# Window-table reads per four tiles on the sync and vector engines, and the order of the vector engine's work in the attention loop

A Trainium2 kernel in raw Bass, reviewed for correctness before it was run.

## The reference

~~~python
import numpy as np
import jax
import jax.numpy as jnp
def _softmax(x, axis=-1):
    return jax.nn.softmax(x, axis=axis)
def _gelu(x):
    return jax.nn.gelu(x, approximate=True)
def _silu(x):
    return jax.nn.silu(x)
def _sigmoid(x):
    return jax.nn.sigmoid(x)
def _layernorm(x, axis=-1, eps=1e-05):
    m = jnp.mean(x, axis=axis, keepdims=True)
    v = jnp.var(x, axis=axis, keepdims=True)
    return (x - m) / jnp.sqrt(v + eps)
def _scatter_add(tgt, idx, src, axis=0):
    return tgt.at[idx].add(src)
def _segment_sum(src, seg, n):
    return jax.ops.segment_sum(src, seg, n)
kernel_name = 'mk_gnn_resnorm_d2_gnn_r32_086d25'
def setup_inputs(seed: int=0):
    np.random.seed(seed)
    _w = jnp.asarray
    def _rec_inputs():
        import jax
        import jax.numpy as jnp
        _gk = jax.random.key(seed)
        x = -0.0001126 + 1 * jax.random.normal(jax.random.fold_in(_gk, 1), (3125, 256), jnp.float32)
        _s = jax.random.randint(jax.random.fold_in(_gk, 2), (25000,), 0, 3125, jnp.int32)
        _d = jax.random.randint(jax.random.fold_in(_gk, 3), (25000,), 0, 3125, jnp.int32)
        _loop = jnp.arange(3125, dtype=jnp.int32)
        src = jnp.concatenate([_s, _d, _loop])
        dst = jnp.concatenate([_d, _s, _loop])
        _o = jnp.argsort(dst, stable=True)
        src = src[_o]
        dst = dst[_o]
        edge_attr_32 = jax.random.uniform(jax.random.fold_in(_gk, 11), (53125, 32), jnp.float32, 0.0, 1)
        edge_type_3 = jax.random.randint(jax.random.fold_in(_gk, 13), (53125,), 0, 3, jnp.int32)
        return (x, src, dst, edge_attr_32, edge_type_3)
    x, src, dst, edge_attr_32, edge_type_3 = _rec_inputs()
    def _L0_gnn_setup():
        import jax, jax.numpy as jnp
        import numpy as np
        import math
        N = 30000
        E = 18750
        IN_DIM = 256
        HID = 64
        EMB = 64
        HEADS = 4
        EPS = 1e-05
        def _glorot(key, shape):
            fan_in, fan_out = (shape[0], shape[1])
            lim = math.sqrt(6.0 / (fan_in + fan_out))
            return jax.random.uniform(key, shape, jnp.float32, -lim, lim)
        def transformer_conv(x, edge_index, wq, bq, wk, bk, wv, bv, ws, bs, heads, out_ch):
            n = x.shape[0]
            q = (x @ wq + bq).reshape(n, heads, out_ch)
            k = (x @ wk + bk).reshape(n, heads, out_ch)
            v = (x @ wv + bv).reshape(n, heads, out_ch)
            src, dst = (edge_index[0], edge_index[1])
            qi, kj, vj = (q[dst], k[src], v[src])
            alpha = jnp.sum(qi * kj, axis=-1) / math.sqrt(out_ch)
            amax = jax.lax.stop_gradient(jax.ops.segment_max(alpha, dst, num_segments=n))
            ex = jnp.exp(alpha - amax[dst])
            denom = jax.ops.segment_sum(ex, dst, num_segments=n)
            alpha = ex / denom[dst]
            out = jax.ops.segment_sum(vj * alpha[..., None], dst, num_segments=n)
            out = out.reshape(n, heads * out_ch)
            return out + x @ ws + bs
        def batch_norm(x, gamma, beta):
            mean = jnp.mean(x, axis=0)
            var = jnp.mean(jnp.square(x - mean), axis=0)
            return (x - mean) * jax.lax.rsqrt(var + EPS) * gamma + beta
        def leaky_relu(x):
            return jnp.where(x >= 0, x, 0.1 * x)
        key = jax.random.key(seed)
        ks = jax.random.split(key, 24)
        inp = {'x': jax.random.normal(ks[0], (N, IN_DIM), jnp.float32), 'edge_index': jax.random.randint(ks[1], (2, E), 0, N, jnp.int64)}
        w1 = HID * HEADS
        inp.update({'w1q': _glorot(ks[2], (IN_DIM, w1)), 'b1q': jnp.zeros((w1,), jnp.float32), 'w1k': _glorot(ks[3], (IN_DIM, w1)), 'b1k': jnp.zeros((w1,), jnp.float32), 'w1v': _glorot(ks[4], (IN_DIM, w1)), 'b1v': jnp.zeros((w1,), jnp.float32), 'w1s': _glorot(ks[5], (IN_DIM, w1)), 'b1s': jnp.zeros((w1,), jnp.float32), 'g1': jnp.ones((w1,), jnp.float32), 'be1': jnp.zeros((w1,), jnp.float32)})
        w2 = EMB * HEADS
        inp.update({'w2q': _glorot(ks[6], (w1, w2)), 'b2q': jnp.zeros((w2,), jnp.float32), 'w2k': _glorot(ks[7], (w1, w2)), 'b2k': jnp.zeros((w2,), jnp.float32), 'w2v': _glorot(ks[8], (w1, w2)), 'b2v': jnp.zeros((w2,), jnp.float32), 'w2s': _glorot(ks[9], (w1, w2)), 'b2s': jnp.zeros((w2,), jnp.float32), 'g2': jnp.ones((w2,), jnp.float32), 'be2': jnp.zeros((w2,), jnp.float32)})
        return inp
    _L0_gnn_all = _L0_gnn_setup()
    _L0_gnn_in = {k: v for k, v in _L0_gnn_all.items() if k in ('w1q', 'b1q', 'w1k', 'b1k', 'w1v', 'b1v', 'w1s', 'b1s', 'g1', 'be1', 'w2q', 'b2q', 'w2k', 'b2k', 'w2v', 'b2v', 'w2s', 'b2s', 'g2', 'be2')}
    del _L0_gnn_all
    def _L1_gnn_setup():
        import jax, jax.numpy as jnp
        import numpy as np
        N_NODES = 50000
        N_EDGES = 25000
        D = 256
        N_REL = 3
        N_LAYERS = 3
        N_DISTS = 32
        def _rgcn_layer(x, src, dst, edge_type, edge_attr, W, root, bias, nn_w, nn_b):
            n = x.shape[0]
            edge_w = edge_attr @ nn_w.T + nn_b
            msg = jax.nn.relu(x[src] * edge_w)
            out = x @ root + bias
            for r in range(N_REL):
                mask = edge_type == r
                m = jnp.where(mask[:, None], msg, 0.0)
                s = jax.ops.segment_sum(m, dst, num_segments=n)
                cnt = jax.ops.segment_sum(mask.astype(x.dtype), dst, num_segments=n)
                mean = s / jnp.maximum(cnt, 1.0)[:, None]
                out = out + mean @ W[r]
            return out
        key = jax.random.key(seed)
        ks = jax.random.split(key, 10)
        x = jax.random.normal(ks[0], (N_NODES, D), dtype=jnp.float32)
        edge_index = jax.random.randint(ks[1], (2, N_EDGES), 0, N_NODES)
        edge_type = jax.random.randint(ks[2], (N_EDGES,), 0, N_REL)
        edge_attr = jax.random.uniform(ks[3], (N_EDGES, N_DISTS), dtype=jnp.float32)
        W = jax.random.normal(ks[4], (N_LAYERS, N_REL, D, D), dtype=jnp.float32) * (1.0 / np.sqrt(D))
        root = jax.random.normal(ks[5], (N_LAYERS, D, D), dtype=jnp.float32) * (1.0 / np.sqrt(D))
        bias = jnp.zeros((N_LAYERS, D), dtype=jnp.float32)
        nn_w = jax.random.normal(ks[6], (D, N_DISTS), dtype=jnp.float32) * (1.0 / np.sqrt(N_DISTS))
        nn_b = jnp.zeros((D,), dtype=jnp.float32)
        return {'x': x, 'edge_index': edge_index, 'edge_type': edge_type, 'edge_attr': edge_attr, 'W': W, 'root': root, 'bias': bias, 'nn_w': nn_w, 'nn_b': nn_b}
    _L1_gnn_all = _L1_gnn_setup()
    _L1_gnn_in = {k: v for k, v in _L1_gnn_all.items() if k in ('W', 'root', 'bias', 'nn_w', 'nn_b')}
    del _L1_gnn_all
    return {'x': x, 'src': src, 'dst': dst, 'edge_attr_32': edge_attr_32, 'edge_type_3': edge_type_3, 'L0_gnn_w1q': _L0_gnn_in['w1q'], 'L0_gnn_b1q': _L0_gnn_in['b1q'], 'L0_gnn_w1k': _L0_gnn_in['w1k'], 'L0_gnn_b1k': _L0_gnn_in['b1k'], 'L0_gnn_w1v': _L0_gnn_in['w1v'], 'L0_gnn_b1v': _L0_gnn_in['b1v'], 'L0_gnn_w1s': _L0_gnn_in['w1s'], 'L0_gnn_b1s': _L0_gnn_in['b1s'], 'L0_gnn_g1': _L0_gnn_in['g1'], 'L0_gnn_be1': _L0_gnn_in['be1'], 'L0_gnn_w2q': _L0_gnn_in['w2q'], 'L0_gnn_b2q': _L0_gnn_in['b2q'], 'L0_gnn_w2k': _L0_gnn_in['w2k'], 'L0_gnn_b2k': _L0_gnn_in['b2k'], 'L0_gnn_w2v': _L0_gnn_in['w2v'], 'L0_gnn_b2v': _L0_gnn_in['b2v'], 'L0_gnn_w2s': _L0_gnn_in['w2s'], 'L0_gnn_b2s': _L0_gnn_in['b2s'], 'L0_gnn_g2': _L0_gnn_in['g2'], 'L0_gnn_be2': _L0_gnn_in['be2'], 'L1_gnn_W': _L1_gnn_in['W'], 'L1_gnn_root': _L1_gnn_in['root'], 'L1_gnn_bias': _L1_gnn_in['bias'], 'L1_gnn_nn_w': _L1_gnn_in['nn_w'], 'L1_gnn_nn_b': _L1_gnn_in['nn_b']}
def reference(x, src, dst, edge_attr_32, edge_type_3, L0_gnn_w1q, L0_gnn_b1q, L0_gnn_w1k, L0_gnn_b1k, L0_gnn_w1v, L0_gnn_b1v, L0_gnn_w1s, L0_gnn_b1s, L0_gnn_g1, L0_gnn_be1, L0_gnn_w2q, L0_gnn_b2q, L0_gnn_w2k, L0_gnn_b2k, L0_gnn_w2v, L0_gnn_b2v, L0_gnn_w2s, L0_gnn_b2s, L0_gnn_g2, L0_gnn_be2, L1_gnn_W, L1_gnn_root, L1_gnn_bias, L1_gnn_nn_w, L1_gnn_nn_b):
    import jax
    import jax.numpy as jnp
    def _L0_gnn_ref(x, edge_index, w1q, b1q, w1k, b1k, w1v, b1v, w1s, b1s, g1, be1, w2q, b2q, w2k, b2k, w2v, b2v, w2s, b2s, g2, be2):
        import jax, jax.numpy as jnp
        import numpy as np
        import math
        N = 30000
        E = 18750
        IN_DIM = 256
        HID = 64
        EMB = 64
        HEADS = 4
        EPS = 1e-05
        def _glorot(key, shape):
            fan_in, fan_out = (shape[0], shape[1])
            lim = math.sqrt(6.0 / (fan_in + fan_out))
            return jax.random.uniform(key, shape, jnp.float32, -lim, lim)
        def transformer_conv(x, edge_index, wq, bq, wk, bk, wv, bv, ws, bs, heads, out_ch):
            n = x.shape[0]
            q = (x @ wq + bq).reshape(n, heads, out_ch)
            k = (x @ wk + bk).reshape(n, heads, out_ch)
            v = (x @ wv + bv).reshape(n, heads, out_ch)
            src, dst = (edge_index[0], edge_index[1])
            qi, kj, vj = (q[dst], k[src], v[src])
            alpha = jnp.sum(qi * kj, axis=-1) / math.sqrt(out_ch)
            amax = jax.lax.stop_gradient(jax.ops.segment_max(alpha, dst, num_segments=n))
            ex = jnp.exp(alpha - amax[dst])
            denom = jax.ops.segment_sum(ex, dst, num_segments=n)
            alpha = ex / denom[dst]
            out = jax.ops.segment_sum(vj * alpha[..., None], dst, num_segments=n)
            out = out.reshape(n, heads * out_ch)
            return out + x @ ws + bs
        def batch_norm(x, gamma, beta):
            mean = jnp.mean(x, axis=0)
            var = jnp.mean(jnp.square(x - mean), axis=0)
            return (x - mean) * jax.lax.rsqrt(var + EPS) * gamma + beta
        def leaky_relu(x):
            return jnp.where(x >= 0, x, 0.1 * x)
        h = transformer_conv(x, edge_index, w1q, b1q, w1k, b1k, w1v, b1v, w1s, b1s, HEADS, HID)
        h = leaky_relu(batch_norm(h, g1, be1))
        h = transformer_conv(h, edge_index, w2q, b2q, w2k, b2k, w2v, b2v, w2s, b2s, HEADS, EMB)
        h = leaky_relu(batch_norm(h, g2, be2))
        return h
    def _L1_gnn_ref(x, edge_index, edge_type, edge_attr, W, root, bias, nn_w, nn_b):
        import jax, jax.numpy as jnp
        import numpy as np
        N_NODES = 50000
        N_EDGES = 25000
        D = 256
        N_REL = 3
        N_LAYERS = 3
        N_DISTS = 32
        def _rgcn_layer(x, src, dst, edge_type, edge_attr, W, root, bias, nn_w, nn_b):
            n = x.shape[0]
            edge_w = edge_attr @ nn_w.T + nn_b
            msg = jax.nn.relu(x[src] * edge_w)
            out = x @ root + bias
            for r in range(N_REL):
                mask = edge_type == r
                m = jnp.where(mask[:, None], msg, 0.0)
                s = jax.ops.segment_sum(m, dst, num_segments=n)
                cnt = jax.ops.segment_sum(mask.astype(x.dtype), dst, num_segments=n)
                mean = s / jnp.maximum(cnt, 1.0)[:, None]
                out = out + mean @ W[r]
            return out
        src, dst = (edge_index[0], edge_index[1])
        h = x
        for l in range(N_LAYERS):
            h = _rgcn_layer(h, src, dst, edge_type, edge_attr, W[l], root[l], bias[l], nn_w, nn_b)
        return h
    edge_index = jnp.stack([src, dst])
    x = _layernorm(x + _L0_gnn_ref(x, edge_index, L0_gnn_w1q, L0_gnn_b1q, L0_gnn_w1k, L0_gnn_b1k, L0_gnn_w1v, L0_gnn_b1v, L0_gnn_w1s, L0_gnn_b1s, L0_gnn_g1, L0_gnn_be1, L0_gnn_w2q, L0_gnn_b2q, L0_gnn_w2k, L0_gnn_b2k, L0_gnn_w2v, L0_gnn_b2v, L0_gnn_w2s, L0_gnn_b2s, L0_gnn_g2, L0_gnn_be2), axis=-1)
    x = _layernorm(x + _L1_gnn_ref(x, edge_index, edge_type_3, edge_attr_32, L1_gnn_W, L1_gnn_root, L1_gnn_bias, L1_gnn_nn_w, L1_gnn_nn_b), axis=-1)
    return x
_drawn_inputs = setup_inputs
def setup_inputs(seed=0):
    import zlib
    import numpy as np
    out = dict(_drawn_inputs(seed))
    spreads = {'L0_gnn_b1q': (0.0, 0.471),
     'L0_gnn_b1k': (0.0, 0.8),
     'L0_gnn_b1v': (0.0, 0.8),
     'L0_gnn_b1s': (0.0, 0.8),
     'L0_gnn_g1': (1.0, 0.2),
     'L0_gnn_be1': (0.0, 0.1),
     'L0_gnn_b2q': (0.0, 0.8),
     'L0_gnn_b2k': (0.0, 0.8),
     'L0_gnn_b2v': (0.0, 0.8),
     'L0_gnn_b2s': (0.0, 0.8),
     'L0_gnn_g2': (1.0, 0.2),
     'L0_gnn_be2': (0.0, 0.1),
     'L1_gnn_bias': (0.0, 0.1),
     'L1_gnn_nn_b': (0.0, 0.1)}
    factors = {}
    for name, (base, spread) in spreads.items():
        noise = np.random.default_rng([zlib.crc32(name.encode()), seed]).standard_normal(out[name].shape)
        drawn = base * np.exp(spread * noise) if base else spread * noise
        out[name] = jnp.asarray(drawn.astype(out[name].dtype))
    for name, factor in factors.items():
        out[name] = (out[name] * factor).astype(out[name].dtype)
    return out
~~~

## The kernel before

This version passed the check below.

Parts that the change does not touch are left out, as marked.

~~~python
from contextlib import ExitStack
import concourse.bass as bass
from concourse import mybir
ALU = mybir.AluOpType
ACT = mybir.ActivationFunctionType
AX = mybir.AxisListType
F32 = mybir.dt.float32
BF16 = mybir.dt.bfloat16
I32 = mybir.dt.int32
P = 128
N, D = 3125, 256
E = 53125
HEADS, HD = 4, 64
VW = HD + 1
ND = 32
NREL = 3
W = 32
NW = -(-N // W)
NT = -(-N // P)
WPT = P // W
NWP = NT * WPT
NP = NT * P
NTAIL = N - (NT - 1) * P
T = (E + NW * (P - 1)) // P
U = 8
TU = 2 * U
Q = 4
QUADS = TU // Q
RL = 4
TRIPS = T // TU
PAIRS = T // 2
EP, EJ = 125, 425
CG = 5
G = EJ // CG
GU = 5
GTRIPS = G // GU
REC = 36
C_SRC, C_DL, C_SEG = ND, ND + 1, ND + 2
SEG = NREL * W
KVW = D + HEADS * VW
UC = 64
NUC = T // UC
NB = -(-NP // 512)
EPS = 1e-5
SCALE = HD ** -0.5
MASKED, RESTART, KEEP = 1e30, 1e29, -1e30
assert EP * EJ == E and T == TRIPS * TU and G == GTRIPS * GU and NWP > NW and T % P == 0
class Count:
    def __init__(self, sem):
        self.sem, self.n = sem, 0
    def inc(self, instruction, by=1):
        instruction.then_inc(self.sem, by)
        self.n += by
        return self.n
def live(trip, u, lag):
    return not isinstance(trip, int) or 0 <= trip * U + u - lag < PAIRS
def run_steps(eng, lag, step):
# ... lines 58 to 62 left out
    for u in range(lag):
        step(TRIPS, u)
def tile_of(trip, u, lag):
    return trip * U + (u - lag), (u - lag) % U, trip if u >= lag else trip - 1
def quads_before(trip, u):
# ... lines 68 to 71 left out
def build(nc, a, out):
    ctx = ExitStack()
    with ctx:
        def sb(name, shape, dt):
            return ctx.enter_context(nc.sbuf_tensor(name, shape, dt))
        def sem(name):
            return ctx.enter_context(nc.semaphore(name))
        def dram(name, shape, dt=F32):
            return nc.dram_tensor(name, shape, dt, kind="Internal").ap()
# ... lines 81 to 112 left out
        REGION = 2 * NP + NWP * P + NWP * VW
# ... lines 114 to 188 left out
        msg = ring_space(2 * 2 * D).rearrange("p (s f) -> p s f", s=2)
        ntop = sb("ntop", [P, TU], F32)
        rden = sb("rden", [P, NWP], F32)
        stats = sb("stats", [P, 2, NB, 6], F32)
# ... lines 193 to 199 left out
        bank = [ctx.enter_context(nc.psum_tensor(f"bank{i}", [P, 512], F32)) for i in range(8)]
# ... lines 201 to 226 left out
        s_gate = sem("s_gate")
        s_gatev = sem("s_gatev")
        s_q = [sem(f"s_q{i}") for i in range(RL)]
        s_dlb = [sem(f"s_dlb{i}") for i in range(2)]
        s_mask = sem("s_mask")
        s_ktp, s_kt, s_sc, s_old, s_top = (sem(n) for n in ("s_ktp", "s_kt", "s_sc", "s_old", "s_top"))
        s_e, s_ep, s_es, s_o, s_acc = (sem(n) for n in ("s_e", "s_ep", "s_es", "s_o", "s_acc"))
        s_tr = sem("s_tr")
        s_add = sem("s_add")
# ... lines 236 to 248 left out
        def event(name):
            if name not in events:
                events[name] = sem("e_" + name)
            return events[name]
        ROWSTEPS = 8
        NPROJ = [NT + 2 * 2 * NB + NT, 2 * 2 * NB + NT]
        LAG_S, LAG_WT, LAG_O, LAG_ACC = 1, 2, 3, 4
        LAG_SUM, LAG_RACC = 1, 2
        STEPD = 4
        def gpsimd_program(g):
            def step(ins):
                return pool_n.inc(ins)
            step(g.memset(ident[:, :], 0.0))
            step(g.memset(before[:, :], 1.0))
# ... lines 263 to 265 left out
            step(g.memset(zeros_b[:, :], 0.0))
            step(g.memset(src_i[:, T:T + TU], 0))
            step(g.memset(nnwt[:, :], 0.0))
            step(g.iota(iota_w[:, :], pattern=[[1, NW]], base=0, channel_multiplier=0,
# ... lines 270 to 290 left out
            def scatter(trip, slot):
                g.wait_ge(s_sea[slot], 16 * (trip + 1))
                g.wait_ge(s_stage, 2 * (trip * GU + slot) + 2)
                g.sem_inc(s_gate)
                for c in range(CG):
                    g.indirect_dma_start(
                        out=rec_d, out_offset=bass.IndirectOffsetOnAxis(ap=stage_row[:, slot, c:c + 1], axis=0),
                        in_=stage[:, slot, c, :], in_offset=None).then_inc(s_scat[slot], 16)
            for slot in range(GU):
# ... lines 300 to 303 left out
            def gather_layer(seq, rows, slot_rows, used, used_base):
                indices = seq * (1 + TRIPS * QUADS)
                def step(trip, u):
                    quad = u // 2
                    if u % 2 == 0:
                        g.wait_ge(s_idx, indices + 1 if isinstance(trip, int) else indices + 1 + (trip - 1) * QUADS + quad + 1)
                    if not isinstance(trip, int):
                        g.wait_ge(used, used_base + trip * U + u - U + 1)
                    g.sem_inc(s_gate)
                    for k in range(2):
                        i = 2 * u + k
                        g.indirect_dma_start(
                            out=slot_rows(i), out_offset=None, in_=rows,
                            in_offset=bass.IndirectOffsetOnAxis(ap=gidx[:, quad, i % Q:i % Q + 1], axis=0)).then_inc(s_g[u], 16)
                run_steps(g, 0, step)
            for l in range(2):
                g.wait_ge(event("tables"), l + 1)
                for slot in range(2):
                    g.wait_ge(s_kvo[slot], 16 * ((NT + 1 - slot) // 2) * (l + 1))
                if l:
                    g.wait_ge(s_o, l * PAIRS)
                g.sem_inc(s_gate)
                gather_layer(l, kv_d[l], kv_slot, s_o, l * PAIRS)
            g.wait_ge(event("normed"), 2)
            g.wait_ge(s_tr, 2 * NT)
            g.memset(racc, 0.0).then_inc(s_clr, 1)
            g.memset(cnt_t[:, :], 0.0).then_inc(s_clr, 1)
            g.wait_ge(s_clr, 2)
            g.memset(eat, 1.0).then_inc(s_clr, 1)
            g.wait_ge(s_clr, 3)
            for l in range(3):
                if l == 0:
                    g.wait_ge(s_h, 16 * NT)
                else:
                    for i in range(4):
                        g.wait_ge(s_ho[l - 1][i], 16 * len(range(i, NT, 4)))
                g.wait_ge(s_o, 2 * PAIRS)
                if l:
                    g.wait_ge(s_prod, l * PAIRS)
                g.sem_inc(s_gate)
                gather_layer(2 + l, h_d[l], lambda i: gring_r[:, i, :], s_prod, l * PAIRS)
                if l < 2:
                    for i in range(NT):
                        g.wait_ge(s_dn, l * NT + i + 1)
                        g.memset(racc[:, :, i * P:(i + 1) * P], 0.0).then_inc(s_clr, 1)
        def windows(engine, pair):
            return nc.values_load_multi_w_load_instructions(
                win_i[0:1, bass.ds(2 * pair, 2)], engines=(engine,), min_val=0, max_val=NW,
                skip_runtime_bounds_check_because="the table counts the windows that end before a tile, of which there are NW")[1]
        def sync_program(sp):
            for t, n in ((dst_e, "dst"), (typ_e, "edge_type_3"), (src_e, "src")):
                sp.dma_start(t[:, :], a[n].rearrange("(p j) -> p j", p=EP)).then_inc(s_edges, 16)
            sp.wait_ge(event("consts"), 1)
            rec_v = rec_d.rearrange("(p t) r -> p t r", p=P)
            for k in range(NUC):
                sp.dma_start(rec_v[:, k * UC:(k + 1) * UC, :], blank).then_inc(s_blank, 16)
            def weights(slot, k, w, done):
                sp.dma_start(wts[:, slot, k, :, :], w.rearrange("(c p) n -> p c n", p=P)).then_inc(done, 16)
            for l in range(2):
                for k, n in enumerate("qkvs"):
                    weights(l, k, a[f"L0_gnn_w{l + 1}{n}"], s_small)
                for t, n in ((bias_q, "b{}q"), (bias_s, "b{}s"), (gamma, "g{}"), (beta, "be{}")):
                    sp.dma_start(t[:, l, :], a["L0_gnn_" + n.format(l + 1)].rearrange("(c p) -> p c", p=P),
                                 allow_slow_non_contiguous=True).then_inc(s_small, 16)
                for k, n in enumerate("kv"):
                    sp.dma_start(bias_kv[:, l, k, :], a[f"L0_gnn_b{l + 1}{n}"].partition_broadcast(P)).then_inc(s_small, 16)
            for l in range(3):
                sp.dma_start(bias_r[:, l, :], a["L1_gnn_bias"][l, :].partition_broadcast(P)).then_inc(s_small, 16)
            sp.dma_start(nnw[:, :, :], a["L1_gnn_nn_w"].rearrange("(c p) j -> p c j", p=P)).then_inc(s_small, 16)
            sp.dma_start(nnwt[ND:ND + 1, :], a["L1_gnn_nn_b"].rearrange("(o f) -> o f", o=1)).then_inc(s_small, 16)
            def load_rows(i, use, sem_used, used):
                tail = i == NT - 1
                slot = 2 if tail else i % 2
                if used is not None:
                    sp.wait_ge(sem_used, used)
                n = NTAIL if tail else P
                sp.dma_start(xr[0:n, slot, :], a["x"][i * P:i * P + n, :]).then_inc(s_xr[slot], 16)
            sp.wait_ge(event("cleared"), 1)
            for i in range(NT):
                load_rows(i, 0, s_proj, i - 1 if 2 <= i < NT - 1 else None)
            for l in range(2):
                if l == 0:
                    kv_base = NT + 4 * NB
                else:
                    kv_base = NPROJ[0] + 4 * NB
                for i in range(NT):
                    sp.wait_ge(s_pev, kv_base + i + 1)
                    sp.dma_start(kv_d[l][i * P:(i + 1) * P, :], kvrow[:, i % 2, :]).then_inc(s_kvo[i % 2], 16)
                if l == 0:
                    for slot in range(GU):
                        sp.wait_ge(s_scat[slot], 16 * CG * GTRIPS)
                    for k in range(NUC):
                        if k >= 2:
                            sp.wait_ge(s_unv, 3 * (k - 1))
                            sp.wait_ge(s_attrs, k - 1)
                        sp.dma_start(chunk[:, k % 2, :, :], rec_v[:, k * UC:(k + 1) * UC, :]).then_inc(s_chunk[k % 2], 16)
                    sp.wait_ge(event("dlt"), 1)
                    sp.dma_start(dlt_d.rearrange("(q t) p -> t q p", t=P), dlt_out[:, :, :]).then_inc(s_dlt, 16)
                    sp.wait_ge(s_dlt, 16)
                sp.wait_ge(s_pev, sum(NPROJ[:l + 1]))
                def step(trip, u):
                    t = trip * TU + 2 * u
                    if u % 2 == 0:
                        b = u // 2 % 2
                        wait_freed(sp, s_mask, (l * TRIPS + trip) * QUADS + u // 2 - 1)
                        sp.dma_start(dlb[:, b, :], dlt_d[bass.ds(t, Q), :].rearrange("t p -> (t p)")
                                     .partition_broadcast(P)).then_inc(s_dlb[b], 16)
                    wait_freed(sp, s_sc, l * PAIRS + trip * U + u - RL + 1)
                    for k, w in enumerate(windows(mybir.EngineType.SP, trip * U + u)):
                        sp.dma_start(qs[:, 2 * (u % RL) + k, :, :],
                                     qblk[:, bass.ds(w, 1), :, :].rearrange("p o c m -> p (o c) m")).then_inc(s_q[u % RL], 16)
                run_steps(sp, 0, step)
            for i in range(NT):
                load_rows(i, 1, s_add, 4 * 2 * NT + i - 1 if 2 <= i < NT - 1 else (4 * 2 * NT if i < 2 else None))
            for l in range(2):
                load_relational(sp, l)
            for i in range(NT):
                sp.wait_ge(s_ln, i + 1)
                sp.dma_start(h_d[0][i * P:(i + 1) * P, :], x1[:, i, :]).then_inc(s_h, 16)
            for l in range(3):
                def step(trip, u):
                    if u % 2:
                        return
                    quad = u // 2
                    wait_freed(sp, s_ew, l * PAIRS + trip * U + u - 2)
                    sp.dma_start(eat[0:ND, quad % 2, :, :],
                                 eat_d[bass.ds(trip, 1), :, quad * P:(quad + 1) * P]
                                 .rearrange("o (q j) e -> (o j) q e", q=Q)).then_inc(s_eat[quad % 2], 16)
                if l == 0:
                    sp.wait_ge(s_clr, 3)
                    for i in range(2):
                        sp.wait_ge(s_eato[i], 16 * NUC * 2)
                run_steps(sp, 0, step)
                if l < 2:
                    for i in range(NT):
                        sp.wait_ge(s_dv, STEPD * (l * NT + i + 1))
                        sp.dma_start(h_d[l + 1][i * P:(i + 1) * P, :], orow[:, i % 4, :]).then_inc(s_ho[l][i % 4], 16)
                    if l == 0:
                        load_relational(sp, 2)
            for i in range(NT):
                n = NTAIL if i == NT - 1 else P
                sp.wait_ge(s_ln, NT + i + 1)
# ... lines 446 to 457 left out
        def tensor_program(pe):
# ... lines 459 to 503 left out
            for l in range(2):
# ... lines 505 to 527 left out
                for j in range(NT):
                    if j >= 2:
                        pe.wait_ge(s_add, 4 * (l * NT + j - 1))
                    for k in range(WPT):
                        ins = pe.transpose(bank[j % 2][0:HD, k * P:(k + 1) * P], acc[:, WPT * j + k, 0:HD], ident[:, :])
                    ins.then_inc(s_tr, 1)
            pe.wait_ge(event("leaky"), 2)
# ... lines 535 to 544 left out
            for l in range(3):
# ... lines 546 to 561 left out
                for i in range(NT):
# ... lines 563 to 572 left out
                    ins.then_inc(s_dn, 1)
                    if l < 2 and i:
                        pe.wait_ge(s_dv, STEPD * n)
                        features(pe, i - 1, orow[:, (i - 1) % 4, :], (l + 1) * NT + i - 1)
# ... lines 577 to 621 left out
        def attention_tiles(pe, l):
            at = l * PAIRS
            def step(trip, u):
                if live(trip, u, LAG_S):
                    p, slot, r = tile_of(trip, u, LAG_S)
                    pe.wait_ge(s_q[slot % RL], 32 * (2 * (l * TRIPS + r) + slot // RL + 1))
                    pe.wait_ge(s_kt, at + p + 1)
                    wait_freed(pe, s_top, 2 * (at + p - 1))
                    for k in range(2):
                        for c in range(2):
                            ins = pe.matmul(bank[2 + slot % 2][c * 2 * W:(c + 1) * 2 * W, k * P:(k + 1) * P],
                                            qs[:, 2 * (slot % RL) + k, c, :], kt[:, slot % 2, k, c * P:(c + 1) * P],
                                            start=True, stop=True)
                    ins.then_inc(s_sc, 1)
                if live(trip, u, 0):
                    p, slot, r = tile_of(trip, u, 0)
                    pe.wait_ge(s_g[slot], 32 * (l * TRIPS + r + 1))
                    wait_freed(pe, s_kt, at + p - 1)
                    for k in range(2):
# ... lines 641 to 644 left out
                if live(trip, u, LAG_WT):
                    p, slot, r = tile_of(trip, u, LAG_WT)
                    pe.wait_ge(s_e, at + p + 1)
                    wait_freed(pe, s_es, at + p - 1)
                    for k in range(2):
                        ins = pe.transpose(bank[4 + slot % 2][:, k * P:(k + 1) * P], et[:, 2 * (slot % RL) + k, 0:P], ident[:, :])
                    ins.then_inc(s_ep, 1)
                if live(trip, u, LAG_O):
                    p, slot, r = tile_of(trip, u, LAG_O)
                    pe.wait_ge(s_es, at + p + 1)
                    wait_freed(pe, s_acc, 2 * (at + p - 1))
                    for k in range(2):
                        for h in range(HEADS):
                            ins = pe.matmul(bank[6 + slot % 2][h * W:(h + 1) * W, k * VW:(k + 1) * VW],
                                            es[:, slot % 2, k, h * W:(h + 1) * W],
                                            kv_slot(2 * slot + k)[:, D + h * VW:D + (h + 1) * VW], start=True, stop=True)
                    ins.then_inc(s_o, 1)
            run_steps(pe, LAG_O, step)
        def relation_tiles(pe, l):
            at = l * PAIRS
            def step(trip, u):
                if live(trip, u, 0):
                    p, slot, r = tile_of(trip, u, 0)
                    b = slot // 2 % 2
                    if slot % 2 == 0:
                        pe.wait_ge(s_eat[b], 16 * (quads_before(l * TRIPS + r, slot) + 1))
                    wait_freed(pe, s_prod, at + p - RL + 1)
                    for k in range(2):
                        ins = pe.matmul(bank[slot % RL][:, k * D:(k + 1) * D], eat[:, b, 2 * (slot % 2) + k, :], nnwt[:, :],
                                        start=True, stop=True)
                    ins.then_inc(s_ew, 1)
                if live(trip, u, LAG_SUM):
                    p, slot, r = tile_of(trip, u, LAG_SUM)
                    if slot % 2 == 0:
                        pe.wait_ge(s_oh, QUADS * (l * TRIPS + r) + slot // 2 + 1)
                    pe.wait_ge(s_msg, at + p + 1)
                    wait_freed(pe, s_racc, 2 * (at + p - RL + 1))
                    b = bank[RL + slot % RL]
                    for k in range(2):
# ... lines 684 to 691 left out
        def scalar_program(act):
            ea_v = a["edge_attr_32"].rearrange("(p j) c -> p j c", p=EP)
            def staging(trip, slot):
                g = trip * GU + slot
                if not isinstance(trip, int):
                    act.wait_ge(s_scat[slot], 16 * CG * trip)
                act.dma_start(stage[:, slot, :, 0:ND], ea_v[:, bass.ds(g * CG, CG), :]).then_inc(s_sea[slot], 16)
                act.wait_ge(s_row, ROWSTEPS * (g + 1))
                act.copy(stage[:, slot, :, ND:REC], meta[:, bass.ds(g * CG, CG), :]).then_inc(s_stage, 1)
                act.copy(stage_row[:, slot, :], row_e[:, bass.ds(g * CG, CG)]).then_inc(s_stage, 1)
            for slot in range(GU):
                staging(0, slot)
# ... lines 704 to 751 left out
        def attention_acts(act, l):
            at = l * PAIRS
            def step(trip, u):
                if live(trip, u, 0):
                    p, slot, r = tile_of(trip, u, 0)
                    act.wait_ge(s_ktp, at + p + 1)
                    wait_freed(act, s_sc, at + p - 1)
                    act.copy(kt[:, slot % 2, :, :].rearrange("p k m -> p (k m)"), bank[slot % 2][:, :]).then_inc(s_kt, 1)
                if live(trip, u, LAG_S):
                    p, slot, r = tile_of(trip, u, LAG_S)
                    wait_freed(act, s_acc, 2 * (at + p - RL + 1))
                    for k in range(2):
                        act.wait_ge(s_top, 2 * (at + p) + k + 1)
                        ins = act.activation(et[:, 2 * (slot % RL) + k, :], xs[:, 2 * (slot % 2) + k, :], ACT.Exp,
                                             bias=ntop[:, 2 * slot + k:2 * slot + k + 1], scale=-1.0)
                    ins.then_inc(s_e, 1)
                if live(trip, u, LAG_WT):
                    p, slot, r = tile_of(trip, u, LAG_WT)
                    act.wait_ge(s_ep, at + p + 1)
                    wait_freed(act, s_o, at + p - 1)
                    act.copy(es[:, slot % 2, :, :].rearrange("p k m -> p (k m)"), bank[4 + slot % 2][:, 0:2 * P]).then_inc(s_es, 1)
            run_steps(act, LAG_WT, step)
        def vector_program(v):
# ... lines 775 to 841 left out
            def rows_of(trip, slot):
# ... lines 843 to 850 left out
                v.wait_ge(s_row, n + 1)
                v.tensor_tensor(rank[:, :, :], rank[:, :, :], onehot_w[:, slot, :, :], ALU.mult).then_inc(s_row, 1)
                v.tensor_tensor(run_tot[0:EP, :], run_tot[0:EP, :], bank[5 + slot % 3][0:EP, 0:NW], ALU.add)\
                    .then_inc(s_row, 1)
                v.wait_ge(s_row, n + 2)
                v.tensor_reduce(pos_f[:, :], rank[:, :, :], AX.X, ALU.add).then_inc(s_row, 1)
                v.wait_ge(s_row, n + 4)
                v.tensor_copy(pos_i[:, :], pos_f[:, :]).then_inc(s_row, 1)
# ... lines 859 to 862 left out
                v.wait_ge(s_row, n + 7)
                v.tensor_tensor(row_e[:, bass.ds(g * CG, CG)], pos_lo[:, :], pos_hi[:, :], ALU.bitwise_or).then_inc(s_row, 1)
            v.wait_ge(s_cntw, G)
            for slot in range(GU):
# ... lines 867 to 874 left out
            for l in range(2):
# ... lines 876 to 885 left out
                first_indices(v)
                step(v.memset(ntop[:, :], 0.0))
                tell("tables", v.memset(acc, 0.0))
                after()
                attended(v, l)
                v.wait_ge(s_acc, (l + 1) * T)
                step(v.tensor_scalar(rden[:, :], acc[:, :, HD], 1e-30, None, ALU.max))
                after()
                step(v.reciprocal(rden[:, :], rden[:, :]))
                after()
                tell("divided", v.tensor_tensor(acc[:, :, 0:HD], acc[:, :, 0:HD],
                                                rden[:, :].unsqueeze(2).to_broadcast([P, NWP, HD]), ALU.mult))
                for j in range(NT):
                    v.wait_ge(s_tr, l * NT + j + 1)
                    for h in range(HEADS):
                        o = st[h % 2 * HD:(h % 2 + 1) * HD, h // 2, j * P:(j + 1) * P].rearrange("p (w d) -> p w d", d=W)
                        v.tensor_tensor(o, bank[j % 2][0:HD, :].rearrange("p (w h d) -> p w h d", h=HEADS, d=W)[:, :, h, :],
                                        o, ALU.add).then_inc(s_add, 1)
                v.wait_ge(s_add, 4 * (l + 1) * NT)
                for c in range(2):
                    for nb in range(NB):
                        n = min(512, N - nb * 512)
                        step(v.bn_stats(stats[:, c, nb, :], st[:, c, nb * 512:nb * 512 + n]))
                after()
                for c in range(2):
                    step(v.bn_aggr(mv[:, c, :], stats[:, c, :, :].rearrange("p b s -> p (b s)")))
                after()
                tell("var", v.tensor_scalar(bn_t[:, :, 0], mv[:, :, 1], EPS, None, ALU.add))
                v.wait_ge(event("std"), l + 1)
                step(v.reciprocal(bn_t[:, :, 1], bn_t[:, :, 1]))
                after()
                step(v.tensor_tensor(bn_t[:, :, 2], bn_t[:, :, 1], gamma[:, l, :], ALU.mult))
                after()
                step(v.tensor_tensor(bn_t[:, :, 3], mv[:, :, 0], bn_t[:, :, 2], ALU.mult))
                after()
                tell("affine", v.tensor_tensor(bn_t[:, :, 3], beta[:, l, :], bn_t[:, :, 3], ALU.subtract))
                v.wait_ge(event("normed"), l + 1)
                step(v.scalar_tensor_tensor(ht[:, 0, :], ht[:, 0, :], 0.1, ht[:, 0, :], ALU.mult, ALU.max))
                tell("leaky", v.scalar_tensor_tensor(ht[:, 1, :], ht[:, 1, :], 0.1, ht[:, 1, :], ALU.mult, ALU.max))
            for i in range(NT):
                slot = 2 if i == NT - 1 else i % 2
                v.wait_ge(s_tr, 2 * NT + i + 1)
                v.wait_ge(s_xr[slot], 16 * (2 if slot == 2 else NT // 2 + i // 2 + 1))
                v.tensor_tensor(x1[:, i, :], bank[i % 2][:, 0:D], xr[:, slot, :], ALU.add).then_inc(s_add, 1)
            v.wait_ge(s_add, 4 * 2 * NT + NT)
            layer_norm(v, step, after, tell, 0)
            v.wait_ge(s_clr, 3)
            for l in range(3):
                related(v, l)
                if l == 0:
                    v.wait_ge(event("cnt"), 1)
                    step(v.tensor_scalar(inv_t[:, :, :].rearrange("p r i -> p (r i)"), bank[7][:, 0:NREL * NT], 1.0, None, ALU.max))
                    after()
                    step(v.reciprocal(inv_t[:, :, :], inv_t[:, :, :]))
                    after()
                for i in range(NT):
                    n = l * NT + i
                    b = 2 * (n % 2)
                    v.wait_ge(s_dn, n + 1)
                    if l < 2 and i >= 4:
                        v.wait_ge(s_ho[l][i % 4], 16 * (i // 4))
                        v.wait_ge(s_htp, (l + 1) * NT + i - 3)
                    o = orow[:, i % 4, :]
                    v.tensor_tensor(o, bank[b][:, 0:D], bias_r[:, l, :], ALU.add).then_inc(s_dv, 1)
                    for r in range(NREL):
                        p = bank[b + (r + 1) // 2][:, (r + 1) % 2 * D:((r + 1) % 2 + 1) * D]
                        v.wait_ge(s_dv, STEPD * n + r + 1)
                        v.scalar_tensor_tensor(o, p, inv_t[:, r, i:i + 1], o, ALU.mult, ALU.add).then_inc(s_dv, 1)
                    if l == 2:
                        v.wait_ge(s_dv, STEPD * (n + 1))
                        step(v.tensor_tensor(x1[:, i, :], x1[:, i, :], o, ALU.add))
            after()
            layer_norm(v, step, after, tell, 1)
        def layer_norm(v, step, after, tell, n):
# ... lines 960 to 964 left out
            after()
            tell("ln_var", v.tensor_scalar(ln_sd[:, :, 0], ln_mv[:, :, 1], EPS, None, ALU.add))
            v.wait_ge(event("ln_std"), n + 1)
            step(v.reciprocal(ln_sd[:, :, 1], ln_sd[:, :, 1]))
            after()
            for i in range(NT):
                v.tensor_scalar(x1[:, i, :], x1[:, i, :], ln_mv[:, i, 0:1], ln_sd[:, i, 1:2], ALU.subtract, ALU.mult)\
                    .then_inc(s_ln, 1)
        def projected(v, l):
# ... lines 974 to 981 left out
            for c in range(2):
                for nb in range(NB):
                    n = min(512, NP - nb * 512)
                    v.wait_ge(s_proj, job + 1)
                    for k in range(2):
                        ins = v.tensor_scalar(qblk[k * HD:(k + 1) * HD, nb * 512 // W:(nb * 512 + n) // W, c, k * W:(k + 1) * W],
                                              bank[job % 4][k * HD:(k + 1) * HD, 0:n].rearrange("p (w d) -> p w d", d=W),
                                              bias_q[k * HD:(k + 1) * HD, l, c:c + 1], -SCALE, ALU.add, ALU.mult)
                        if k == 0:
                            vec_n.inc(ins)
                    ins.then_inc(s_pev, 1)
                    job += 1
            v.wait_ge(s_vec, vec_n.n)
            for c in range(2):
                for nb in range(NB):
                    n = min(512, NP - nb * 512)
                    v.wait_ge(s_proj, job + 1)
                    v.tensor_scalar(st[:, c, nb * 512:nb * 512 + n], bank[job % 4][:, 0:n], bias_s[:, l, c:c + 1], None, ALU.add)\
                        .then_inc(s_pev, 1)
                    job += 1
            for i in range(NT):
                v.wait_ge(s_proj, job + 1)
                done = 16 * (l * ((NT + 1 - i % 2) // 2) + i // 2)
                if done:
                    v.wait_ge(s_kvo[i % 2], done)
                vec_n.inc(v.tensor_tensor(kvrow[:, i % 2, 0:D], bank[job % 4][:, 0:D], bias_kv[:, l, 0, :], ALU.add))
                v.wait_ge(s_vec, vec_n.n)
                v.tensor_tensor(kvrow[:, i % 2, D:].rearrange("p (h v) -> p h v", v=VW)[:, :, 0:HD],
                                bank[job % 4][:, D:2 * D].rearrange("p (h v) -> p h v", v=HD),
                                bias_kv[:, l, 1, :].rearrange("p (h v) -> p h v", v=HD), ALU.add).then_inc(s_pev, 1)
                job += 1
        def first_indices(v):
            v.tensor_copy(gidx[:, :, :].rearrange("p q i -> p (q i)"), src_i[:, 0:TU]).then_inc(s_idx, 1)
        def next_indices(v, slot, r):
            v.tensor_copy(gidx[:, slot // 2, :], src_i[:, bass.ds((r + 1) * TU + slot // 2 * Q, Q)]).then_inc(s_idx, 1)
        def attended(v, l):
            at = l * PAIRS
            def step(trip, u):
                if u % 2 == 0 and live(trip, u, 0):
                    b = u // 2 % 2
                    v.wait_ge(s_dlb[b], 16 * (quads_before(l * TRIPS + trip, u) + 1))
                    v.tensor_scalar(mask[:, b, :, :].rearrange("p t e -> p (t e)"), dlb[:, b, :], part_dl[:, 0:1], MASKED,
                                    ALU.not_equal, ALU.mult).then_inc(s_mask, 1)
                if live(trip, u, LAG_ACC):
                    p, slot, r = tile_of(trip, u, LAG_ACC)
                    v.wait_ge(s_o, at + p + 1)
                    for k, w in enumerate(windows(mybir.EngineType.DVE, p)):
                        wait_freed(v, s_acc, 2 * (at + p) + k)
                        o = acc[:, bass.ds(w, 1), :].rearrange("p o v -> p (o v)")
                        v.scalar_tensor_tensor(o, o, et[:, 2 * (slot % RL) + k, P:P + 1],
                                               bank[6 + slot % 2][:, k * VW:(k + 1) * VW], ALU.mult, ALU.add).then_inc(s_acc, 1)
                    if slot % 2:
                        next_indices(v, slot, r)
                if live(trip, u, LAG_S):
                    p, slot, r = tile_of(trip, u, LAG_S)
                    wait_freed(v, s_e, at + p - 1)
                    if slot % 2 == 0:
                        v.wait_ge(s_mask, QUADS * (l * TRIPS + r) + slot // 2 + 1)
                    for k in range(2):
                        i = 2 * slot + k
                        x = xs[:, 2 * (slot % 2) + k, :]
                        wait_freed(v, s_top, 2 * (at + p) + k)
                        v.tensor_tensor(x[:, P:P + 1], ntop[:, (i - 1) % TU:(i - 1) % TU + 1],
                                        restart[:, bass.ds(2 * p + k, 1)], ALU.max).then_inc(s_old, 1)
                        if k == 0:
                            v.wait_ge(s_sc, at + p + 1)
                        v.wait_ge(s_old, 2 * (at + p) + k + 1)
                        v.sem_inc(s_gatev)
                        v.tensor_tensor_reduce(x[:, 0:P], bank[2 + slot % 2][:, k * P:(k + 1) * P],
                                               mask[:, slot // 2 % 2, 2 * (slot % 2) + k, :],
                                               1.0, x[:, P:P + 1], ALU.add, ALU.min, ntop[:, i:i + 1]).then_inc(s_top, 1)
            run_steps(v, LAG_ACC, step)
        def related(v, l):
            at = l * PAIRS
            def step(trip, u):
                if u % 2 == 0 and live(trip, u, 0):
                    b = u // 2 % 2
                    wait_freed(v, s_sp, at + trip * U + u - 2)
                    v.tensor_tensor(oh[:, b, :, :],
                                    seg_f[:, bass.ds(trip * TU + 2 * u, Q)].unsqueeze(2).to_broadcast([P, Q, SEG]),
                                    iota_seg[:, :].unsqueeze(1).to_broadcast([P, Q, SEG]), ALU.is_equal).then_inc(s_oh, 1)
                if live(trip, u, 0):
                    p, slot, r = tile_of(trip, u, 0)
                    v.wait_ge(s_g[slot], 32 * ((2 + l) * TRIPS + r + 1))
                    v.wait_ge(s_ew, at + p + 1)
                    wait_freed(v, s_msg, at + p - 1)
                    v.tensor_tensor(prod[:, slot % 2, :], bank[slot % RL][:, :],
                                    gring_r[:, 2 * slot:2 * slot + 2, :].rearrange("p k f -> p (k f)"), ALU.mult).then_inc(s_prod, 1)
                    if slot % 2:
                        next_indices(v, slot, r)
                if live(trip, u, LAG_RACC):
                    p, slot, r = tile_of(trip, u, LAG_RACC)
                    b = bank[RL + slot % RL]
                    v.wait_ge(s_sp, at + p + 1)
                    for k, w in enumerate(windows(mybir.EngineType.DVE, p)):
                        if l == 0:
                            wait_freed(v, s_rc, 2 * (at + p) + k)
                            c = cnt_t[:, bass.ds(w, 1)]
                            v.tensor_tensor(c, c, b[0:SEG, 4 * SEG + k:4 * SEG + k + 1], ALU.add).then_inc(s_rc, 1)
                        wait_freed(v, s_racc, 2 * (at + p) + k)
                        if l and k == 0 and isinstance(trip, int) and p == 0:
                            v.wait_ge(s_clr, 3 + l * NT)
                        o = racc[:, :, bass.ds(w * W, W)]
                        v.tensor_tensor(o, o, b[:, 2 * k * SEG:2 * (k + 1) * SEG].rearrange("p (s d) -> p s d", d=W), ALU.add)\
                            .then_inc(s_racc, 1)
            first_indices(v)
            run_steps(v, LAG_RACC, step)
        block = ctx.enter_context(nc.Block())
        @block.gpsimd
        def _(g):
            gpsimd_program(g)
        @block.sync
        def _(sp):
            sync_program(sp)
        @block.tensor
        def _(pe):
            tensor_program(pe)
        @block.scalar
        def _(act):
            scalar_program(act)
        @block.vector
        def _(v):
            vector_program(v)
def kernel(**inputs):
    import numpy as np
    import concourse.bacc as bacc
    from concourse.bass_utils import run_bass_kernel_spmd
    nc = bacc.Bacc("TRN2", target_bir_lowering=False, num_devices=1)
    arrays, aps = {}, {}
    for name, value in inputs.items():
        array = np.ascontiguousarray(value)
        arrays["in_" + name] = array
        aps[name] = nc.dram_tensor("in_" + name, array.shape, mybir.dt.from_np(array.dtype), kind="ExternalInput").ap()
    out = nc.dram_tensor("out", (N, D), F32, kind="ExternalOutput").ap()
    build(nc, aps, out)
    return run_bass_kernel_spmd(nc, [arrays], core_ids=[0]).results[0]["out"]
~~~

## The change

The window numbers that address `acc`, `qblk`, `racc` and `cnt_t` are loaded four at a time, once per two pairs of tiles, instead of two at a time for every pair. The four values are kept in `pair_w` for the even step and the odd step after it. In the attention loop the vector engine's two serial chains, the running minimum of the scores and the accumulation of window sums, are interleaved instruction by instruction. Within a step, each chain's wait on its own previous result is then covered by an instruction of the other chain, and at even steps the mask for the next quad fills the last gap.

~~~diff
--- before.py
+++ after.py
@@ -346,11 +346,12 @@
                     for i in range(NT):
                         g.wait_ge(s_dn, l * NT + i + 1)
                         g.memset(racc[:, :, i * P:(i + 1) * P], 0.0).then_inc(s_clr, 1)
         def windows(engine, pair):
-            return nc.values_load_multi_w_load_instructions(
-                win_i[0:1, bass.ds(2 * pair, 2)], engines=(engine,), min_val=0, max_val=NW,
+            w = nc.values_load_multi_w_load_instructions(
+                win_i[0:1, bass.ds(2 * pair, Q)], engines=(engine,), min_val=0, max_val=NW,
                 skip_runtime_bounds_check_because="the table counts the windows that end before a tile, of which there are NW")[1]
+            return {0: w[0:2], 1: w[2:4]}
         def sync_program(sp):
             for t, n in ((dst_e, "dst"), (typ_e, "edge_type_3"), (src_e, "src")):
                 sp.dma_start(t[:, :], a[n].rearrange("(p j) -> p j", p=EP)).then_inc(s_edges, 16)
             sp.wait_ge(event("consts"), 1)
@@ -400,17 +401,19 @@
                     sp.wait_ge(event("dlt"), 1)
                     sp.dma_start(dlt_d.rearrange("(q t) p -> t q p", t=P), dlt_out[:, :, :]).then_inc(s_dlt, 16)
                     sp.wait_ge(s_dlt, 16)
                 sp.wait_ge(s_pev, sum(NPROJ[:l + 1]))
+                pair_w = {}
                 def step(trip, u):
                     t = trip * TU + 2 * u
                     if u % 2 == 0:
                         b = u // 2 % 2
                         wait_freed(sp, s_mask, (l * TRIPS + trip) * QUADS + u // 2 - 1)
                         sp.dma_start(dlb[:, b, :], dlt_d[bass.ds(t, Q), :].rearrange("t p -> (t p)")
                                      .partition_broadcast(P)).then_inc(s_dlb[b], 16)
+                        pair_w.update(windows(mybir.EngineType.SP, trip * U + u))
                     wait_freed(sp, s_sc, l * PAIRS + trip * U + u - RL + 1)
-                    for k, w in enumerate(windows(mybir.EngineType.SP, trip * U + u)):
+                    for k, w in enumerate(pair_w[u % 2]):
                         sp.dma_start(qs[:, 2 * (u % RL) + k, :, :],
                                      qblk[:, bass.ds(w, 1), :, :].rearrange("p o c m -> p (o c) m")).then_inc(s_q[u % RL], 16)
                 run_steps(sp, 0, step)
             for i in range(NT):
@@ -1015,45 +1018,63 @@
         def next_indices(v, slot, r):
             v.tensor_copy(gidx[:, slot // 2, :], src_i[:, bass.ds((r + 1) * TU + slot // 2 * Q, Q)]).then_inc(s_idx, 1)
         def attended(v, l):
             at = l * PAIRS
+            pair_w = {}
+            def old_top(p, slot, k):
+                i = 2 * slot + k
+                wait_freed(v, s_top, 2 * (at + p) + k)
+                v.tensor_tensor(xs[:, 2 * (slot % 2) + k, P:P + 1], ntop[:, (i - 1) % TU:(i - 1) % TU + 1],
+                                restart[:, bass.ds(2 * p + k, 1)], ALU.max).then_inc(s_old, 1)
+            def new_top(p, slot, r, k):
+                i = 2 * slot + k
+                x = xs[:, 2 * (slot % 2) + k, :]
+                if k == 0:
+                    if slot % 2 == 0:
+                        v.wait_ge(s_mask, QUADS * (l * TRIPS + r) + slot // 2 + 1)
+                    v.wait_ge(s_sc, at + p + 1)
+                v.wait_ge(s_old, 2 * (at + p) + k + 1)
+                v.sem_inc(s_gatev)
+                v.tensor_tensor_reduce(x[:, 0:P], bank[2 + slot % 2][:, k * P:(k + 1) * P],
+                                       mask[:, slot // 2 % 2, 2 * (slot % 2) + k, :],
+                                       1.0, x[:, P:P + 1], ALU.add, ALU.min, ntop[:, i:i + 1]).then_inc(s_top, 1)
+            def add_sums(p, slot, k):
+                if k == 0:
+                    v.wait_ge(s_o, at + p + 1)
+                wait_freed(v, s_acc, 2 * (at + p) + k)
+                o = acc[:, bass.ds(pair_w[slot % 2][k], 1), :].rearrange("p o v -> p (o v)")
+                v.scalar_tensor_tensor(o, o, et[:, 2 * (slot % RL) + k, P:P + 1],
+                                       bank[6 + slot % 2][:, k * VW:(k + 1) * VW], ALU.mult, ALU.add).then_inc(s_acc, 1)
             def step(trip, u):
+                scored, summed = live(trip, u, LAG_S), live(trip, u, LAG_ACC)
+                ps, slot_s, rs = tile_of(trip, u, LAG_S)
+                pa, slot_a, ra = tile_of(trip, u, LAG_ACC)
+                if summed and slot_a % 2 == 0:
+                    pair_w.update(windows(mybir.EngineType.DVE, pa))
+                if scored:
+                    wait_freed(v, s_e, at + ps - 1)
+                    old_top(ps, slot_s, 0)
+                if summed:
+                    add_sums(pa, slot_a, 0)
+                if scored:
+                    new_top(ps, slot_s, rs, 0)
+                if summed:
+                    add_sums(pa, slot_a, 1)
+                if scored:
+                    old_top(ps, slot_s, 1)
+                if summed and slot_a % 2:
+                    next_indices(v, slot_a, ra)
                 if u % 2 == 0 and live(trip, u, 0):
                     b = u // 2 % 2
                     v.wait_ge(s_dlb[b], 16 * (quads_before(l * TRIPS + trip, u) + 1))
                     v.tensor_scalar(mask[:, b, :, :].rearrange("p t e -> p (t e)"), dlb[:, b, :], part_dl[:, 0:1], MASKED,
                                     ALU.not_equal, ALU.mult).then_inc(s_mask, 1)
-                if live(trip, u, LAG_ACC):
-                    p, slot, r = tile_of(trip, u, LAG_ACC)
-                    v.wait_ge(s_o, at + p + 1)
-                    for k, w in enumerate(windows(mybir.EngineType.DVE, p)):
-                        wait_freed(v, s_acc, 2 * (at + p) + k)
-                        o = acc[:, bass.ds(w, 1), :].rearrange("p o v -> p (o v)")
-                        v.scalar_tensor_tensor(o, o, et[:, 2 * (slot % RL) + k, P:P + 1],
-                                               bank[6 + slot % 2][:, k * VW:(k + 1) * VW], ALU.mult, ALU.add).then_inc(s_acc, 1)
-                    if slot % 2:
-                        next_indices(v, slot, r)
-                if live(trip, u, LAG_S):
-                    p, slot, r = tile_of(trip, u, LAG_S)
-                    wait_freed(v, s_e, at + p - 1)
-                    if slot % 2 == 0:
-                        v.wait_ge(s_mask, QUADS * (l * TRIPS + r) + slot // 2 + 1)
-                    for k in range(2):
-                        i = 2 * slot + k
-                        x = xs[:, 2 * (slot % 2) + k, :]
-                        wait_freed(v, s_top, 2 * (at + p) + k)
-                        v.tensor_tensor(x[:, P:P + 1], ntop[:, (i - 1) % TU:(i - 1) % TU + 1],
-                                        restart[:, bass.ds(2 * p + k, 1)], ALU.max).then_inc(s_old, 1)
-                        if k == 0:
-                            v.wait_ge(s_sc, at + p + 1)
-                        v.wait_ge(s_old, 2 * (at + p) + k + 1)
-                        v.sem_inc(s_gatev)
-                        v.tensor_tensor_reduce(x[:, 0:P], bank[2 + slot % 2][:, k * P:(k + 1) * P],
-                                               mask[:, slot // 2 % 2, 2 * (slot % 2) + k, :],
-                                               1.0, x[:, P:P + 1], ALU.add, ALU.min, ntop[:, i:i + 1]).then_inc(s_top, 1)
+                if scored:
+                    new_top(ps, slot_s, rs, 1)
             run_steps(v, LAG_ACC, step)
         def related(v, l):
             at = l * PAIRS
+            pair_w = {}
             def step(trip, u):
                 if u % 2 == 0 and live(trip, u, 0):
                     b = u // 2 % 2
                     wait_freed(v, s_sp, at + trip * U + u - 2)
@@ -1072,9 +1093,11 @@
                 if live(trip, u, LAG_RACC):
                     p, slot, r = tile_of(trip, u, LAG_RACC)
                     b = bank[RL + slot % RL]
                     v.wait_ge(s_sp, at + p + 1)
-                    for k, w in enumerate(windows(mybir.EngineType.DVE, p)):
+                    if slot % 2 == 0:
+                        pair_w.update(windows(mybir.EngineType.DVE, p))
+                    for k, w in enumerate(pair_w[slot % 2]):
                         if l == 0:
                             wait_freed(v, s_rc, 2 * (at + p) + k)
                             c = cnt_t[:, bass.ds(w, 1)]
                             v.tensor_tensor(c, c, b[0:SEG, 4 * SEG + k:4 * SEG + k + 1], ALU.add).then_inc(s_rc, 1)
~~~

## The check

The check is the build for the chip, then a run in the instruction-level simulator with its race detector on. The run must end, and the outputs must be finite and agree with the reference within bounds. The ways it can end:

A. it passes
B. a data race: two accesses to the same memory (SBUF, PSUM or DRAM) that nothing orders, a PSUM bank conflict among them
C. a semaphore race: a wait that different increments can meet, or an increment or clear that is not ordered with a wait and can change what the wait sees
D. deadlock or hang: instructions wait on each other for ever, whether the build finds the cycle, the simulator stops, or the run times out
E. NaN or inf turns up in an output or on the way
F. wrong values: finite, but they differ from the reference by more than the check allows
G. a read of memory that was never written or still holds another tile's data, or an access out of bounds
H. the build refuses the kernel: no space, an operand or instruction that the hardware rules do not allow, or a check of the builder such as low-precision accumulation
I. the chip stops the program with an error

## The review, before the run

Constants: T = 512, TRIPS = 32, U = 8, PAIRS = 256, Q = 4. Below, t = trip·U + u, with layer offset `at` dropped. At step t the vector engine scores pair t−1 and sums pair t−4.

**Window values.** `windows` reads `win_i[0:1, bass.ds(2 * pair, Q)]`.
- Entries 2p and 2p+1 belong to pair p, and 2p+2 and 2p+3 to pair p+1, so `{0: w[0:2], 1: w[2:4]}` is right when p is even.
- On SP the load is at even u. In `attended` the slot is (u−4)%8 and in `related` (u−2)%8, both even exactly when u is even.
- A load and both its uses therefore lie in one trip body, so no register value crosses the loop edge. Trip 0 begins at u=4 (`attended`) and u=2 (`related`) with slot 0, which loads first.
- The largest index is 2·254+4 = 512, the same end as before. The epilogue loads pairs 252 and 254.
- The cost is four live registers instead of two across two steps. A register shortage or a limit on the load's width is the remaining build risk.

**Running minimum.** The increments alternate `s_old`, `s_top`, `s_old`, `s_top`, as before.
- `old_top` waits for `2 * (at + p) + k` on `s_top`, so the `ntop` it reads is complete. `new_top` waits for `s_old` at `2 * (at + p) + k + 1`.
- `xs` has two pair buffers. Pair t−1 overwrites that of t−3, and `wait_freed(v, s_e, at + ps - 1)` stands before the first write; `s_e` ≥ t−2 means exp(t−3) is done.

**Mask.** Its write now comes after `old_top(ps, slot_s, 1)`.
- At even u the following `new_top(ps, slot_s, rs, 1)` reads the previous quad's buffer, so it is not the one being written.
- The overwritten buffer was last read by pair t−3. The preceding wait for `s_top` ≥ 2(t−1)+1 covers that read.
- The new quad is first read at step t+1, whose `new_top` k=0 waits on `s_mask`. The odd pair follows on the same engine.
- `dlb` is still refilled only after `s_mask`, and `s_dlb[b]` has one load in flight.

**Sums.** `add_sums` waits for `s_o` at k=0 and for the previous `s_acc` at each k, so two updates of the same `acc` window are ordered.
- Banks 6 and 7 are protected by PE's wait for `s_acc` ≥ 2(p−1).
- `et` is protected by ACT's wait for `s_acc` ≥ 2(p−3).
- `next_indices` still follows the `s_o` of the odd pair, so both gathers that used that quad of `gidx` have ended.

**Deadlock.** This was the largest suspicion, because sums and scores are now entangled within a step.
- Sum t−4 needs o(t−4), which PE issues in step t−1. That chain needs es(t−4), ep(t−3), exp(t−3) and `s_acc` ≥ 2(t−5). The vector engine supplied all of these by step t−2.
- Score t−1 needs PE's first group of step t. That needs kt(t−1), q(t−1) and `s_top` ≥ 2(t−2), again from vector step t−2 or earlier.
- The gather of pair t needs the index copy made at vector step t−3 or earlier.
- The late mask for quad q = t/2 needs SP's load, which needs masks only through q−2, written at step t−4.
- No wait points to a later instruction of the same step, so there is no cycle.

**PSUM banks.** Scores(t−1) go to the bank last used by t−3, and PE waits for that pair's `s_top`. Bank use elsewhere is unchanged.

**Prologue and epilogue.** At t=0 only the mask runs. At TRIPS, u=0 still scores pair 255, u=0..3 sum pairs 252..255, and no mask is made. Semaphore totals per layer are unchanged: `s_top` 512, `s_acc` 512, `s_mask` 128, `s_idx` 1+128.

**Numerics.** Operands and the order within each chain are the same, so values do not change.

The place that deserves the least trust is the longer life of the four loaded values in `pair_w`, since register allocation is not visible in this text.

A 87%, B 3%, C 1%, D 3%, E 0.5%, F 1%, G 0.5%, H 3.5%, I 0.5%.

Forecast: A.

## The result

The version passed the check.

## Which parts matter

Each of these was run through the same check:

- the change without its part at lines 1025 to 1052 (from `if live(trip, u, LAG_ACC):`) of the kernel before: was refused by the build ("IndexError: For AP AP { tensor: Py(0x7f4c6d434180), offset: Int(0), ap: BoxedI64Pairs([[512, 1], [1, 512]]), const_val: None, runtime_checks: RuntimeChecks(None), dep_tracking_offset: None }, index DynSlice(start=510, size=4, step=1), with start_max=510, for dimension 1 is out of range [0, 512). This range may be overly conservative - you can refine it with nc.s_assert_within/ge/le() /   line 1099, in attended: run_steps(v, LAG_ACC, step) /   line 64, in run_steps: step(TRIPS, u)")

## Why

**The end of the window table.** `windows` now reads `win_i[0:1, bass.ds(2 * pair, Q)]`, four entries from `2 * pair`. The build's message in the reduced run gives a dimension of 512, so a read of four must start at 508 or lower. Every call left in the version stands under an even test: `if u % 2 == 0:` on SP, `slot_a % 2 == 0` in `attended`, `slot % 2 == 0` in `related`. The highest even pair is 254, and 2·254 + 4 = 512 ends on the last entry.

The reduced run decides this point. It kept the old `attended` blocks, which call `windows(mybir.EngineType.DVE, p)` for every pair. In the epilogue at u = 3 the pair is 32·8 + 3 − 4 = 255, so the read starts at 510 with size 4. The build refused exactly that slice. The same leftover block would also have enumerated the new dict, giving its keys 0 and 1 as windows, and added every sum a second time. The run stopped before either could show (not run).

**The loop edge.** `pair_w` is a Python dict filled while the step is traced, so a use must follow its load in the same traced body. The lags of the users are 0, `LAG_ACC` = 4 and `LAG_RACC` = 2, all even. Slot 2m is therefore handled at an even u and slot 2m + 1 at the next u, and u = 0 reloads wherever its pair is live. With an odd lag, u = 0 in the loop would handle an odd slot, whose load stands at u = 7, the end of the body. The trace would then use values left in the dict by an earlier trace (not run).

**Order inside the vector step.** `old_top` with k = 1 waits for `s_top` to reach 2(at + p) + 1, and that increment comes from `new_top` with k = 0. In the code `new_top(ps, slot_s, rs, 0)` stands before `old_top(ps, slot_s, 1)`. Swapped, the waiter would stand ahead of its holder in one engine's queue and neither would run (not run).

The sums keep their own chain: `wait_freed(v, s_acc, 2 * (at + p) + k)` stands before each update. This matters because consecutive tiles may name the same window of `acc`.

**The mask moved late.** At even t the mask for quad t/2 overwrites the buffer of quad t/2 − 2, last read by pair t − 3. `old_top` for pair t − 1 has by then waited for `s_top` past that pair. The `new_top(ps, slot_s, rs, 1)` after the mask reads the other buffer, since pair t − 1 is odd and belongs to quad t/2 − 1. Pair t first reads the new mask one step later, behind `v.wait_ge(s_mask, ...)`.

**Cross-engine waits.** Step t of the vector engine needs o(t − 4) and the scores of pair t − 1. PE issues these in its steps t − 1 and t. What they need from the vector engine, `s_acc` through pair t − 6 and `s_top` through pair t − 3, comes from vector step t − 2. So interleaving sums and scores within one step closes no cycle.

**Index reuse.** `next_indices` still follows the `s_o` wait of the odd pair. PE waited on `s_g` for both pairs of the quad before those outputs, so their gathers have landed.

**Not settled.** The one reduced run tests the table bound only. The orderings above rest on the code and the passing run. How many registers the longer-lived window values take is not shown. Nothing printed says whether the interleaving saved time.

## On a chip

The pass gives no time, so whether the other chain's instruction really covers the waits within a step on a chip is open. The Trainium skill's VectorE page says a same-engine read of a just-written value can be stale without a semaphore; the code keeps its waits on `s_old`, `s_top` and `s_acc` between such pairs, but no chip run is shown.

## The review in hindsight

The forecast of A was right. The deciding step was the window arithmetic: "The largest index is 2·254+4 = 512, the same end as before", together with the finding that load and both uses "lie in one trip body". The reduced run later confirmed the first half from the other side, since pair 255 gives start 510 and size 4 and is refused.

The deadlock section counted the steps of PE and SP against the vector engine's and found every need met by step t − 2 or earlier. That was the right way to close the largest suspicion.

The place named as least trustworthy, register life, turned out harmless in the build. The review did not say that an even lag is the condition that keeps `pair_w` valid, but it worked out the parity for each lag in use, so its conclusion holds for these lags.

## What to carry to other kernels

When a table read is widened to serve two steps, work out start plus size for the last call in the epilogue and find every call site that still runs on odd steps; here one leftover per-pair call was enough for the build to refuse the kernel. A value loaded in a step of a traced loop and kept in Python for a later step needs its load and all its uses in one trip body, so where one load serves an even and an odd step, check each lag's parity. When two serial chains on one engine are interleaved, check that every wait on the engine's own results is met by an instruction standing earlier in that queue, and trace each wait on another engine back to work that does not depend on a later instruction of this one.
